# A change to a kernel

A Trainium2 kernel in Tile for eight cores. Each change is traced through the code before it is run; then its result is given, and at the end why.

## The inputs

From the reference program:

~~~python
kernel_name = 'mk_seq_postln_d1_jaxref_r8_56b916'
_drawn_inputs = setup_float32
def setup_float32(seed: int=0):
    np.random.seed(seed)
    _w = jnp.asarray
    def _L0_attn_setup():
        import jax, jax.numpy as jnp
        import numpy as np
        D_MODEL = 256
        N_QUERY = 4
        N_HEAD = 8
        D_HEAD = D_MODEL // (N_QUERY * N_HEAD)
        D_KV = D_HEAD * N_HEAD
        BATCH, SEQ = (2, 256)
        key = jax.random.key(0)
        ks = jax.random.split(key, 5)
        w_scale = 1.0 / np.sqrt(D_MODEL).astype(np.float32)
        x = jax.random.normal(ks[0], (BATCH, SEQ, D_MODEL), jnp.float32)
        Wq = jax.random.normal(ks[1], (D_MODEL, D_MODEL), jnp.float32) * w_scale
        Wk = jax.random.normal(ks[2], (D_KV, D_MODEL), jnp.float32) * w_scale
        Wv = jax.random.normal(ks[3], (D_KV, D_MODEL), jnp.float32) * w_scale
        memory = jax.random.normal(ks[4], (D_KV, D_KV), jnp.float32) * 0.02
        memory_norm = jnp.ones((D_KV, 1), jnp.float32)
        memory_weight = jnp.ones((1,), jnp.float32)
        return dict(x=x, Wq=Wq, Wk=Wk, Wv=Wv, memory=memory, memory_norm=memory_norm, memory_weight=memory_weight)
    _L0_attn_in = _L0_attn_setup()
    def _L0_ffn_setup():
        import jax, jax.numpy as jnp
        import numpy as np
        D_MODEL = 256
        D_EXPERT = 1024
        EPS = 1e-08
        def ternary_quant(w):
            scale = jnp.mean(jnp.abs(w)) + EPS
            q = jnp.clip(jnp.round(w / scale), -1.0, 1.0) * scale
            return w + jax.lax.stop_gradient(q - w)
        key = jax.random.key(0)
        k_x, k_up, k_gate, k_down = jax.random.split(key, 4)
        std_in = 1.0 / np.sqrt(D_MODEL)
        std_exp = 1.0 / np.sqrt(D_EXPERT)
        return {'x': jax.random.normal(k_x, (4, 256, D_MODEL), dtype=jnp.float32), 'W_up': jax.random.normal(k_up, (D_EXPERT, D_MODEL), dtype=jnp.float32) * std_in, 'W_gate': jax.random.normal(k_gate, (D_EXPERT, D_MODEL), dtype=jnp.float32) * std_in, 'W_down': jax.random.normal(k_down, (D_MODEL, D_EXPERT), dtype=jnp.float32) * std_exp}
    _L0_ffn_in = _L0_ffn_setup()
    _d = {'L0_attn_x': _L0_attn_in['x'], 'L0_attn_Wq': _L0_attn_in['Wq'], 'L0_attn_Wk': _L0_attn_in['Wk'], 'L0_attn_Wv': _L0_attn_in['Wv'], 'L0_attn_memory': _L0_attn_in['memory'], 'L0_attn_memory_norm': _L0_attn_in['memory_norm'], 'L0_attn_memory_weight': _L0_attn_in['memory_weight'], 'L0_ffn_W_up': _L0_ffn_in['W_up'], 'L0_ffn_W_gate': _L0_ffn_in['W_gate'], 'L0_ffn_W_down': _L0_ffn_in['W_down']}
    _x0 = _d['L0_attn_x']
    _d['L0_attn_x'] = jax.random.normal(jax.random.fold_in(jax.random.key(0), 1), (2, 1024, 256), dtype=_x0.dtype)
    del _x0
    return _d
def setup_float32(seed=0):
    import zlib
    import numpy as np
    out = dict(_drawn_inputs(seed))
    spreads = {'L0_attn_memory_norm': (1.0, 0.2)}
    factors = {}
    for name, (base, spread) in spreads.items():
        noise = np.random.default_rng([zlib.crc32(name.encode()), seed]).standard_normal(out[name].shape)
        drawn = base * np.exp(spread * noise) if base else spread * noise
        out[name] = jnp.asarray(drawn.astype(out[name].dtype))
    for name, factor in factors.items():
        out[name] = (out[name] * factor).astype(out[name].dtype)
    return out
def setup_inputs():
    return {k: jnp.asarray(v).astype(jnp.bfloat16) for k, v in setup_float32(0).items()}
~~~

## The kernel

This version passes the check below. Lines that stand in the diff are not repeated here, as marked.

~~~python
import concourse.bass as bass
import concourse.tile as tile
from concourse import mybir
from concourse.libnrt import (
    PhysicalAddress,
    get_dma_mask_from_physical,
    logical_to_physical_core_id,
)
from concourse.masks import make_identity
FP32 = mybir.dt.float32
BF16 = mybir.dt.bfloat16
I32 = mybir.dt.int32
ALU = mybir.AluOpType
AF = mybir.ActivationFunctionType
AX = mybir.AxisListType
ENG = mybir.EngineType
NH, NQ, DH, D, T, E = 8, 4, 8, 256, 1024, 1024
# ... lines 18 to 30 stand in the diff
        tc.tile_pool(name="pp", bufs=3) as ppool,
        tc.tile_pool(name="ps_s", bufs=2, space=bass.MemoryType.PSUM) as ps_s,
# ... lines 33 to 349 stand in the diff
            for arm in tc.SwitchCoreId([ENG.Pool, ENG.SP, ENG.Activation]):
                node = arm.pa.node_id
                rank = arm.logical % 8
                root = logical_to_physical_core_id(arm.logical - rank, node, trn_type="TRN2")
                if rank == 0:
                    cc.wait_entry_barrier(synchronizes=[recv[:]])
                    for b in range(2):
                        nc.scalar.dma_start(out=out_v[:, b, 0, :], in_=ytiles[b][:])
                    for b in range(2):
                        total = 0
                        for rr in range(1, 8):
                            src = logical_to_physical_core_id(arm.logical + rr, node, trn_type="TRN2")
                            total += bin(get_dma_mask_from_physical(src, root)).count("1")
                        cc.wait_inc(cc.sems[b], total, acquire=[recv[:, b]])
                        nc.sync.dma_start(out=out_v[:, b, 1:8, :], in_=recv[:, b, 1:8, :])
                else:
                    me = arm.pa.phys
                    pa = PhysicalAddress.from_phys(root, node_id=node)
                    for b in range(2):
                        cc.remote_dma(
                            recv[:, b, rank, :],
                            ytiles[b][:],
                            remote_sem=cc.sems[b],
                            pid=pa.pnc,
                            routing_id=pa.rid,
                            dma_engine_mask=get_dma_mask_from_physical(me, root),
                        )
~~~

## The check

Each version is built for the chip and then run in the instruction-level simulator with its race detector on. The run must end, and the outputs must be finite and agree with the reference within bounds. A version can fail by a data race, a semaphore race, a deadlock, NaN or inf, wrong values, a read of memory that it has not written, or a refusal by the build. The simulator fills memory that was never written with NaN and refuses most reads of bytes that still belong to an earlier tile. Tile gives a tile its slot at its first write; tiles of one tag take their slots in the order in which the code first writes them, while other ready work may be reordered; a deadlock over slots is found when the kernel is built.

## Change 1, to the kernel above

~~~diff
--- before.py
+++ after.py
@@ -18,13 +18,419 @@
 SCALE = float(DH) ** -0.5
 def input_shard_spec():
     return {"L0_attn_x": ("core_a", None, None)}
-def kernel(tc, ins, outs):
-    nc = tc.nc
+def compute(nc, tc, ins, ytiles, cp, wp, ppool, ps_s, ps_o, ps_m):
     x = ins["L0_attn_x"]
-    out = outs[0]
     wq, wk, wv = ins["L0_attn_Wq"], ins["L0_attn_Wk"], ins["L0_attn_Wv"]
     mem, mnorm, mweight = ins["L0_attn_memory"], ins["L0_attn_memory_norm"], ins["L0_attn_memory_weight"]
     wup, wgate, wdown = ins["L0_ffn_W_up"], ins["L0_ffn_W_gate"], ins["L0_ffn_W_down"]
+    V, S, P, G, SP = nc.vector, nc.scalar, nc.tensor, nc.gpsimd, nc.sync
+    xs = cp.tile([128, 4, 2, D], BF16, name="xs")
+    wqs = cp.tile([128, 2, D], BF16, name="wqs")
+    wks = cp.tile([64, D], BF16, name="wks")
+    wvs = cp.tile([64, D], BF16, name="wvs")
+    mem2b = cp.tile([128, 65], BF16, name="mem2b")
+    mw = cp.tile([128, 1], BF16, name="mw")
+    ident = cp.tile([128, 128], BF16, name="ident")
+    wqp = cp.tile([128, 2, NQ, 2, 128], BF16, name="wqp")
+    wkp = cp.tile([128, 2, 2, 128], BF16, name="wkp")
+    va = cp.tile([128, 8, NH, DH + 1], BF16, name="va")
+    ones = cp.tile([128, 128], FP32, name="ones")
+    wut = cp.tile([128, 2, E], BF16, name="wut")
+    wgt = cp.tile([128, 2, E], BF16, name="wgt")
+    wdt = cp.tile([128, 8, D], BF16, name="wdt")
+    S.dma_start(out=wqs[:], in_=wq[:, :].rearrange("(o p) d -> p o d", p=128))
+    S.dma_start(out=wks[:], in_=wk[:, :])
+    S.preload_act_table(AF.Exp)
+    V.memset(wqp[:].bitcast(I32), 0)
+    make_identity(nc, ident[:])
+    G.memset(wkp[:], 0.0)
+    G.dma_start(out=wvs[:], in_=wv[:, :])
+    G.memset(va[:, :, :, DH : DH + 1], 1.0)
+    G.memset(ones[:], 1.0)
+    G.dma_start(out=mw[:], in_=mweight[None, :].to_broadcast([128, 1]))
+    for p0 in (0, 64):
+        G.dma_start(out=mem2b[p0 : p0 + 64, 0:64], in_=mem[:, :])
+        G.dma_start(out=mem2b[p0 : p0 + 64, 64:65], in_=mnorm[:, :])
+    mem2 = cp.tile([128, 65], FP32, name="mem2")
+    G.tensor_copy(mem2[:], mem2b[:])
+    j = SP.partition_id() & 3
+    for c in range(4):
+        off = ((j + c) & 3) * 256
+        SP.dma_start(
+            out=xs[:, c, :, :],
+            in_=x[0, bass.ds(off, 256), :].rearrange("(t p) d -> p t d", p=128),
+        )
+    SP.dma_start_transpose(out=wut[:], in_=wup[:, :])
+    SP.dma_start_transpose(out=wgt[:], in_=wgate[:, :])
+    SP.dma_start_transpose(out=wdt[:], in_=wdown[:, :])
+    wvt = cp.tile([128, 2, 64], BF16, name="wvt")
+    xt = cp.tile([128, 2, T], BF16, name="xt")
+    kp = cp.tile([128, 2, T], BF16, name="kp")
+    qp = cp.tile([128, 2, 2, NQ, 128], BF16, name="qp")
+    h0 = ps_s.tile([128, 1536], FP32, name="h0", tag="s")
+    h1 = ps_s.tile([128, 1536], FP32, name="h1", tag="s")
+    wqT = h0[:, 0:256].bitcast(BF16).rearrange("p (dh q) -> p dh q", dh=2)
+    x0T = h0[:, 512:768].bitcast(BF16).rearrange("p (dh t) -> p dh t", dh=2)
+    k0 = h0[:, 1024:1280]
+    wkvT = h1[:, 0:128].bitcast(BF16).rearrange("p (w dh q) -> p w dh q", w=2, dh=2)
+    q0 = h1[:, 512:1024]
+    for dh in range(2):
+        for o in range(2):
+            P.transpose(
+                wqT[:, dh, o * 128 : (o + 1) * 128], wqs[:, o, dh * 128 : (dh + 1) * 128], ident[:]
+            )
+    wqp_v = wqp[:].rearrange("p dh q g (r i) -> p dh (q g r) i", r=4)
+    wqT_v = wqT.rearrange("p dh (n i) -> p dh n i", i=8)
+    V.tensor_copy(wqp_v[:, 0, :, 0:8], wqT_v[:, 0])
+    S.copy(wqp_v[:, 1, :, 0:8], wqT_v[:, 1])
+    wqc = cp.tile([128, 2, D], BF16, name="wqc")
+    G.tensor_copy(wqc[:].rearrange("p dh (n i) -> p dh n i", i=8), wqp_v[:, :, :, 0:8])
+    for dh in range(2):
+        P.transpose(wkvT[:, 0, dh, :], wks[:, dh * 128 : (dh + 1) * 128], ident[0:64, 0:64])
+    V.tensor_copy(
+        wkp[:].rearrange("p dh g (r i) -> p (dh g r) i", r=4)[:, :, 0:8],
+        wkvT[:, 0].rearrange("p dh (n i) -> p (dh n) i", i=8),
+    )
+    def x_transposes(dst, c, ts):
+        for t in ts:
+            for dh in range(2):
+                P.transpose(
+                    dst[:, dh, t * 128 : (t + 1) * 128],
+                    xs[:, c, t, dh * 128 : (dh + 1) * 128],
+                    ident[:],
+                )
+    def k_proj(dst, g, lo, n):
+        for dh in range(2):
+            P.matmul(dst, wkp[:, dh, g, :], xt[:, dh, lo : lo + n], start=dh == 0, stop=dh == 1)
+    def q_proj(dst, g, b):
+        for q in range(NQ):
+            for dh in range(2):
+                P.matmul(
+                    dst[:, q * 128 : (q + 1) * 128],
+                    wqp[:, dh, q, g, :],
+                    xt[:, dh, b * 128 : (b + 1) * 128],
+                    start=dh == 0,
+                    stop=dh == 1,
+                )
+    def v_proj(dst, c):
+        for t in range(2):
+            for dh in range(2):
+                P.matmul(
+                    dst[:, t * 64 : (t + 1) * 64],
+                    xt[:, dh, (c * 2 + t) * 128 : (c * 2 + t + 1) * 128],
+                    wvt[:, dh, :],
+                    start=dh == 0,
+                    stop=dh == 1,
+                )
+    def v_evac(src, c):
+        V.tensor_copy(
+            va[:, 2 * c : 2 * c + 2, :, 0:8], src.rearrange("p (t h i) -> p t h i", t=2, h=NH)
+        )
+    x_transposes(x0T, 0, (0, 1))
+    S.copy(xt[:, :, 0:128], x0T[:, :, 0:128])
+    V.tensor_copy(xt[:, :, 128:256], x0T[:, :, 128:256])
+    k_proj(k0[:, 0:128], 0, 0, 128)
+    V.tensor_copy(kp[:, 0, 0:128], k0[:, 0:128])
+    q_proj(q0, 0, 0)
+    q0v = q0.rearrange("p (q s) -> p q s", q=NQ)
+    S.copy(qp[:, 0, 0, 0:2, :], q0v[:, 0:2])
+    V.tensor_copy(qp[:, 0, 0, 2:4, :], q0v[:, 2:4])
+    k_proj(k0[:, 128:256], 0, 128, 128)
+    V.tensor_copy(kp[:, 0, 128:256], k0[:, 128:256])
+    order = [(t, h) for t in (0, 1) for h in range(4)] + [(t, h) for t in (0, 1) for h in range(4, 8)]
+    order += [(t, h) for t in range(2, 8) for h in range(NH)]
+    units = [(0, t, h) for t, h in order] + [(1, t, h) for t in range(8) for h in range(NH)]
+    groups = [units[u : u + 3] for u in range(0, len(units), 3)]
+    NG = len(groups)
+    sc, pts, ops = {}, {}, {}
+    def scores(i):
+        sc[i] = ps_s.tile([128, 1536], FP32, name="sps", tag="s")
+        for k, (b, t, h) in enumerate(groups[i]):
+            g, r = h // 4, h % 4
+            P.matmul(
+                sc[i][:, k * 512 : (k + 1) * 512],
+                kp[32 * r : 32 * r + 32, g, t * 128 : (t + 1) * 128],
+                qp[32 * r : 32 * r + 32, g, b, :, :],
+                start=True,
+                stop=True,
+            )
+    def expo(i):
+        n = len(groups[i]) * 512
+        pts[i] = ppool.tile([128, 1536], BF16, name="pt")
+        S.activation(pts[i][:, 0:n], sc[i][:, 0:n], AF.Exp, scale=SCALE)
+    def pv(i):
+        for k, (b, t, h) in enumerate(groups[i]):
+            first = b not in ops
+            if first:
+                ops[b] = ps_o.tile([128, 512], FP32, name="ops", tag="o")
+            for q in range(NQ):
+                o = (q * NH + h) * (DH + 1)
+                P.matmul(
+                    ops[b][:, o : o + DH + 1],
+                    pts[i][:, k * 512 + q * 128 : k * 512 + (q + 1) * 128],
+                    va[:, t, h, :],
+                    start=first and q == 0,
+                    stop=t == 7,
+                    skip_group_check=True,
+                )
+    scores(0)
+    m = ps_m.tile([128, 512], FP32, name="m", tag="m")
+    k_proj(m[:, 0:256], 1, 0, 256)
+    V.tensor_copy(kp[:, 1, 0:256], m[:, 0:256])
+    scores(1)
+    q1 = ps_o.tile([128, 512], FP32, name="q1", tag="o")
+    q_proj(q1, 1, 0)
+    V.tensor_copy(qp[:, 1, 0, :, :], q1[:].rearrange("p (q s) -> p q s", q=NQ))
+    h1b = h1
+    m = ps_m.tile([128, 512], FP32, name="m", tag="m")
+    wvT = m[:, 384:448].bitcast(BF16).rearrange("p (dh q) -> p dh q", dh=2)
+    for dh in range(2):
+        P.transpose(wvT[:, dh, :], wvs[:, dh * 128 : (dh + 1) * 128], ident[0:64, 0:64])
+    V.tensor_copy(wvt[:], wvT)
+    slots = {i: [] for i in range(NG)}
+    def tproj(mm, c):
+        if c < 4:
+            xT = mm[:, 0:256].bitcast(BF16).rearrange("p (dh t) -> p dh t", dh=2)
+            x_transposes(xT, c, (0, 1))
+            V.tensor_copy(xt[:, :, c * 256 : (c + 1) * 256], xT)
+        v_proj(mm[:, 256:384], c - 1)
+        v_evac(mm[:, 256:384], c - 1)
+    tproj(m, 1)
+    def kchunk(c):
+        mm = ps_m.tile([128, 512], FP32, name="m", tag="m")
+        for g in range(2):
+            k_proj(mm[:, g * 256 : (g + 1) * 256], g, c * 256, 256)
+        V.tensor_copy(
+            kp[:, :, c * 256 : (c + 1) * 256], mm[:].rearrange("p (g t) -> p g t", g=2)
+        )
+    def tchunk(c):
+        tproj(ps_m.tile([128, 512], FP32, name="m", tag="m"), c)
+    for c in range(1, 4):
+        slots[2 * c - 2].append(lambda c=c: kchunk(c))
+        slots[2 * c - 1].append(lambda c=c: tchunk(c + 1))
+    def qb(g):
+        mm = ps_m.tile([128, 512], FP32, name="m", tag="m")
+        q_proj(mm, g, 1)
+        V.tensor_copy(qp[:, g, 1, :, :], mm[:].rearrange("p (q s) -> p q s", q=NQ))
+    slots[11].append(lambda: qb(0))
+    slots[13].append(lambda: qb(1))
+    sg = cp.tile([128, 2, 256], FP32, name="sg")
+    qe = cp.tile([128, 2, 256], FP32, name="qe")
+    base = cp.tile([128, 2, D], FP32, name="base")
+    wmix = cp.tile([128, 1], FP32, name="wmix")
+    wcmp = cp.tile([128, 1], FP32, name="wcmp")
+    held = {}
+    def qc():
+        mm = ps_m.tile([128, 512], FP32, name="m", tag="m")
+        held["qc"] = mm
+        for o in range(2):
+            for dh in range(2):
+                P.matmul(
+                    mm[:, o * 256 : (o + 1) * 256],
+                    wqc[:, dh, o * 128 : (o + 1) * 128],
+                    xt[:, dh, 0:256],
+                    start=dh == 0,
+                    stop=dh == 1,
+                )
+    def elu():
+        mm = held["qc"][:].rearrange("p (o s) -> p o s", o=2)
+        th = cp.tile([128, 1], FP32, name="th")
+        S.activation(th[:], mw[:], AF.Tanh, scale=0.5)
+        S.activation(qe[:], mm, AF.Exp)
+        V.tensor_scalar(wmix[:], th[:], 0.5, 0.5, ALU.mult, ALU.add)
+        V.tensor_scalar(wcmp[:], th[:], -0.5, 0.5, ALU.mult, ALU.add)
+        V.tensor_scalar(qe[:], qe[:], 1.0, -1.0, ALU.min, ALU.add)
+        V.scalar_tensor_tensor(sg[:], mm, 0.0, qe[:], ALU.max, ALU.add)
+    def amem(b):
+        mm = ps_m.tile([128, 512], FP32, name="m", tag="m")
+        av = mm[:, 0:260].rearrange("p (q f) -> p q f", q=NQ)
+        for q in range(NQ):
+            p0 = (q % 2) * 64
+            P.matmul(
+                av[:, q, :],
+                sg[p0 : p0 + 64, q // 2, b * 128 : (b + 1) * 128],
+                mem2[p0 : p0 + 64, :],
+                start=True,
+                stop=True,
+            )
+        rd = wp.tile([128, NQ], FP32, name="rd")
+        V.reciprocal(rd[:], av[:, :, 64])
+        V.tensor_scalar(rd[:], rd[:], wmix[:], None, ALU.mult)
+        bv = base[:, b, :].rearrange("p (q f) -> p q f", q=NQ)
+        V.tensor_tensor(bv, av[:, :, 0:64], rd[:].unsqueeze(2).to_broadcast([128, NQ, 64]), ALU.mult)
+        V.tensor_tensor(base[:, b, :], base[:, b, :], xs[:, 0, b, :], ALU.add)
+    slots[7].append(qc)
+    slots[9].append(elu)
+    slots[15].append(lambda: amem(0))
+    slots[17].append(lambda: amem(1))
+    red = cp.tile([128, 12], FP32, name="red")
+    scl = cp.tile([128, 3], FP32, name="scl")
+    thr = cp.tile([128, 3], FP32, name="thr")
+    nthr = cp.tile([128, 3], FP32, name="nthr")
+    hsu = cp.tile([128, 1], FP32, name="hsu")
+    call = cp.tile([128, 1], FP32, name="call")
+    wts = (wut, wgt, wdt)
+    tu = cp.tile([128, 2, E], BF16, name="tu")
+    tg = cp.tile([128, 2, E], BF16, name="tg")
+    td = cp.tile([128, 8, D], BF16, name="td")
+    terns = (tu, tg, td)
+    def flat(t):
+        return t[:].rearrange("p a b -> p (a b)")
+    def abs_piece(k, i):
+        V.tensor_reduce(
+            red[:, k * 4 + i : k * 4 + i + 1],
+            flat(wts[k])[:, i * 512 : (i + 1) * 512],
+            AX.X,
+            ALU.add,
+            apply_absolute_value=True,
+        )
+    for n in range(12):
+        slots[6 + n].append(lambda n=n: abs_piece(n // 4, n % 4))
+    def scales():
+        mm = ps_m.tile([128, 512], FP32, name="m", tag="m")
+        P.matmul(mm[:, 0:12], ones[:], red[:], start=True, stop=True)
+        V.tensor_reduce(scl[:], mm[:, 0:12].rearrange("p (k i) -> p k i", k=3), AX.X, ALU.add)
+        V.tensor_scalar(scl[:], scl[:], 1.0 / (D * E), 1e-8, ALU.mult, ALU.add)
+        V.tensor_scalar(thr[:], scl[:], 0.5, None, ALU.mult)
+        V.tensor_scalar(nthr[:], scl[:], -0.5, None, ALU.mult)
+        V.tensor_copy(hsu[:], thr[:, 0:1])
+        V.tensor_tensor(call[:], scl[:, 1:2], scl[:, 2:3], ALU.mult)
+        V.tensor_tensor(call[:], call[:], hsu[:], ALU.mult)
+    def ternary(k, i):
+        w = flat(wts[k])[:, i * 1024 : (i + 1) * 1024]
+        o = flat(terns[k])[:, i * 1024 : (i + 1) * 1024]
+        neg = wp.tile([128, 1024], BF16, name="neg")
+        V.tensor_scalar(neg[:], w, nthr[:, k : k + 1], None, ALU.is_lt)
+        V.tensor_scalar(o, w, thr[:, k : k + 1], None, ALU.is_gt)
+        V.tensor_tensor(o, o, neg[:], ALU.subtract)
+    slots[18].append(scales)
+    slots[19].append(lambda: ternary(0, 0))
+    slots[19].append(lambda: ternary(0, 1))
+    slots[20].append(lambda: ternary(1, 0))
+    slots[26].append(lambda: ternary(1, 1))
+    slots[27].append(lambda: ternary(2, 0))
+    slots[29].append(lambda: ternary(2, 1))
+    def layernorm(dsts, src, tag):
+        st = wp.tile([128, 6], FP32, name="st" + tag)
+        ag = wp.tile([128, 2], FP32, name="ag" + tag)
+        v = wp.tile([128, 1], FP32, name="v" + tag)
+        w = wp.tile([128, 1], FP32, name="w" + tag)
+        y0 = wp.tile([128, 1], FP32, name="ya" + tag)
+        y1 = wp.tile([128, 1], FP32, name="yb" + tag)
+        y2 = wp.tile([128, 1], FP32, name="yc" + tag)
+        a0 = wp.tile([128, 1], FP32, name="aa" + tag)
+        a1 = wp.tile([128, 1], FP32, name="ab" + tag)
+        V.bn_stats(st[:], src)
+        V.bn_aggr(ag[:], st[:])
+        V.tensor_scalar(v[:], ag[:, 1:2], 1e-5, None, ALU.add)
+        V.tensor_scalar(
+            y0[:].bitcast(I32), v[:].bitcast(I32), -0.5, float(0x5F3759DF), ALU.mult, ALU.add
+        )
+        V.tensor_scalar(w[:], v[:], 0.0625, None, ALU.mult)
+        V.scalar_tensor_tensor(a0[:], y0[:], v[:], y0[:], ALU.mult, ALU.mult)
+        V.scalar_tensor_tensor(y1[:], a0[:], -3.0, y0[:], ALU.add, ALU.mult)
+        V.scalar_tensor_tensor(a1[:], y1[:], w[:], y1[:], ALU.mult, ALU.mult)
+        V.scalar_tensor_tensor(y2[:], a1[:], -0.75, y1[:], ALU.add, ALU.mult)
+        for d in dsts:
+            V.tensor_scalar(d, src, ag[:, 0:1], y2[:], ALU.subtract, ALU.mult)
+    class Tail:
+        def __init__(self, b):
+            self.b = b
+            self.t = {}
+        def norm1(self):
+            rec = wp.tile([128, NQ * NH], FP32, name="rec")
+            ov = ops[self.b][:, 0:288].rearrange("p (n e) -> p n e", e=DH + 1)
+            V.reciprocal(rec[:], ov[:, :, DH])
+            xr = wp.tile([128, D], FP32, name="xr")
+            V.scalar_tensor_tensor(
+                xr[:].rearrange("p (n i) -> p n i", i=DH),
+                ov[:, :, 0:DH],
+                wcmp[:],
+                rec[:].unsqueeze(2).to_broadcast([128, NQ * NH, DH]),
+                ALU.mult,
+                ALU.mult,
+            )
+            V.tensor_tensor(xr[:], xr[:], base[:, self.b, :], ALU.add)
+            self.x1 = wp.tile([128, D], FP32, name="x1")
+            self.x1b = wp.tile([128, D], BF16, name="x1b")
+            layernorm([self.x1b[:], self.x1[:]], xr[:], "a")
+        def trans(self):
+            tps = ps_m.tile([128, 512], FP32, name="m", tag="m")
+            tv = tps[:, 0:128].bitcast(BF16)
+            for dh in range(2):
+                P.transpose(
+                    tv[:, dh * 128 : (dh + 1) * 128], self.x1b[:, dh * 128 : (dh + 1) * 128], ident[:]
+                )
+            self.x1t = wp.tile([128, 2, 128], BF16, name="x1t")
+            V.tensor_copy(self.x1t[:], tv.rearrange("p (a s) -> p a s", a=2))
+            self.hid = wp.tile([128, 8, 128], BF16, name="hid")
+        def up(self, e0, n, pool):
+            if pool is ps_m:
+                f = ps_m.tile([128, 512], FP32, name="m", tag="m")
+                u, g = f[:, 0 : n * 128], f[:, 256 : 256 + n * 128]
+            else:
+                f = ps_s.tile([128, 1536], FP32, name="sps", tag="s")
+                u, g = f[:, 0 : n * 128], f[:, 512 : 512 + n * 128]
+            for dst, w in ((u, tu), (g, tg)):
+                for k in range(n):
+                    for dh in range(2):
+                        P.matmul(
+                            dst[:, k * 128 : (k + 1) * 128],
+                            w[:, dh, (e0 + k) * 128 : (e0 + k + 1) * 128],
+                            self.x1t[:, dh, :],
+                            start=dh == 0,
+                            stop=dh == 1,
+                        )
+            self.t[e0] = (n, u, g)
+        def act(self, e0):
+            n, u, g = self.t[e0]
+            t = wp.tile([128, 512], FP32, name="t")
+            tv = t[:, 0 : n * 128]
+            S.activation(tv, u, AF.Tanh, scale=hsu[:])
+            V.scalar_tensor_tensor(tv, tv, 1.0, u, ALU.add, ALU.mult)
+            V.tensor_tensor(
+                self.hid[:, e0 : e0 + n, :].rearrange("p a s -> p (a s)"), tv, g, ALU.mult
+            )
+        def down(self, ks):
+            if 0 in ks:
+                self.dps = ps_m.tile([128, 512], FP32, name="m", tag="m")
+            for k in ks:
+                P.matmul(
+                    self.dps[:, 0:256], self.hid[:, k, :], td[:, k, :], start=k == 0, stop=k == 7
+                )
+        def norm2(self):
+            z = wp.tile([128, D], FP32, name="z")
+            V.scalar_tensor_tensor(
+                z[:], self.dps[:, 0:256], call[:], self.x1[:], ALU.mult, ALU.add
+            )
+            layernorm([ytiles[self.b][:]], z[:], "b")
+    ta, tb = Tail(0), Tail(1)
+    slots[21].append(ta.norm1)
+    slots[25].append(ta.trans)
+    for n in range(4):
+        slots[26 + 2 * n].append(lambda n=n: ta.up(2 * n, 2, ps_m))
+        slots[28 + 2 * n].insert(0, lambda n=n: ta.act(2 * n))
+    slots[36].append(lambda: ta.down(range(0, 4)))
+    slots[37].append(lambda: ta.down(range(4, 8)))
+    slots[37].append(ta.norm2)
+    for i in range(NG):
+        expo(i)
+        if i + 2 < NG:
+            scores(i + 2)
+        pv(i)
+        for f in slots[i]:
+            f()
+    tb.norm1()
+    tb.trans()
+    for e0 in (0, 4):
+        tb.up(e0, 4, ps_s)
+    for e0 in (0, 4):
+        tb.act(e0)
+        tb.down(range(e0, e0 + 4))
+    tb.norm2()
+def kernel(tc, ins, outs):
+    nc = tc.nc
+    out = outs[0]
     with (
         tc.tile_pool(name="const", bufs=1) as cp,
         tc.tile_pool(name="work", bufs=2) as wp,
@@ -33,317 +439,10 @@
         tc.tile_pool(name="ps_o", bufs=1, space=bass.MemoryType.PSUM) as ps_o,
         tc.tile_pool(name="ps_m", bufs=1, space=bass.MemoryType.PSUM) as ps_m,
     ):
-        nc.scalar.preload_act_table(AF.Exp)
-        xs = cp.tile([128, 4, 2, D], BF16, name="xs")
-        wqs = cp.tile([128, 2, D], BF16, name="wqs")
-        wks = cp.tile([64, D], BF16, name="wks")
-        wvs = cp.tile([64, D], BF16, name="wvs")
-        pid = nc.sync.partition_id()
-        j = pid & 3
-        nc.scalar.dma_start(out=wqs[:], in_=wq[:, :].rearrange("(o p) d -> p o d", p=128))
-        nc.scalar.dma_start(out=wks[:], in_=wk[:, :])
-        for c in range(4):
-            off = ((j + c) & 3) * 256
-            nc.sync.dma_start(
-                out=xs[:, c, :, :],
-                in_=x[0, bass.ds(off, 256), :].rearrange("(t p) d -> p t d", p=128),
-            )
-        nc.scalar.dma_start(out=wvs[:], in_=wv[:, :])
-        mems = cp.tile([64, 65], BF16, name="mems")
-        nc.gpsimd.dma_start(out=mems[:, 0:64], in_=mem[:, :])
-        nc.gpsimd.dma_start(out=mems[:, 64:65], in_=mnorm[:, :])
-        mw = cp.tile([128, 1], BF16, name="mw")
-        nc.gpsimd.dma_start(out=mw[:], in_=mweight[None, :].to_broadcast([128, 1]))
-        ident = cp.tile([128, 128], BF16, name="ident")
-        make_identity(nc, ident[:])
-        wqp = cp.tile([128, 2, 2, NQ, 128], BF16, name="wqp")
-        wkp = cp.tile([128, 2, 2, 128], BF16, name="wkp")
-        va = cp.tile([128, 8, NH, DH + 1], BF16, name="va")
-        nc.vector.memset(wqp[:].bitcast(I32), 0)
-        nc.gpsimd.memset(wkp[:], 0.0)
-        nc.gpsimd.memset(va[:], 1.0)
-        ones = cp.tile([128, 128], FP32, name="ones")
-        nc.gpsimd.memset(ones[:], 1.0)
-        wut = cp.tile([128, 2, E], BF16, name="wut")
-        wgt = cp.tile([128, 2, E], BF16, name="wgt")
-        wdt = cp.tile([128, 8, D], BF16, name="wdt")
-        nc.sync.dma_start_transpose(out=wut[:], in_=wup[:, :])
-        nc.sync.dma_start_transpose(out=wgt[:], in_=wgate[:, :])
-        nc.sync.dma_start_transpose(out=wdt[:], in_=wdown[:, :])
-        wvt = cp.tile([128, 2, 64], BF16, name="wvt")
-        wps = ps_s.tile([128, 3072], BF16, name="wps", tag="s")
-        wps2 = wps[:, 0:512].rearrange("p (dh q) -> p dh q", dh=2)
-        for dh in range(2):
-            for o in range(2):
-                nc.tensor.transpose(
-                    wps2[:, dh, o * 128 : (o + 1) * 128],
-                    wqs[:, o, dh * 128 : (dh + 1) * 128],
-                    ident[:],
-                )
-        wqp_v = wqp[:].rearrange("p dh g q (r i) -> p dh g q r i", r=4)
-        for dh in range(2):
-            src = wps2[:, dh, :].rearrange("p (q g r i) -> p g q r i", q=4, g=2, r=4)
-            for g in range(2):
-                if g == 0:
-                    nc.vector.tensor_copy(wqp_v[:, dh, g, :, :, 0:8], src[:, g])
-                else:
-                    nc.scalar.copy(wqp_v[:, dh, g, :, :, 0:8], src[:, g])
-        wps3 = wps[:, 1024:1280].rearrange("p (w dh q) -> p w dh q", w=2, dh=2)
-        for w, wt in ((0, wks), (1, wvs)):
-            for dh in range(2):
-                nc.tensor.transpose(
-                    wps3[:, w, dh, :], wt[:, dh * 128 : (dh + 1) * 128], ident[0:64, 0:64]
-                )
-        wkp_v = wkp[:].rearrange("p dh g (r i) -> p dh g r i", r=4)
-        for dh in range(2):
-            nc.vector.tensor_copy(
-                wkp_v[:, dh, :, :, 0:8],
-                wps3[:, 0, dh, :].rearrange("p (g r i) -> p g r i", g=2, r=4),
-            )
-        nc.vector.tensor_copy(wvt[:], wps3[:, 1])
-        th = cp.tile([128, 1], FP32, name="th")
-        wmix = cp.tile([128, 1], FP32, name="wmix")
-        wcmp = cp.tile([128, 1], FP32, name="wcmp")
-        nc.scalar.activation(th[:], mw[:], AF.Tanh, scale=0.5)
-        nc.vector.tensor_scalar(wmix[:], th[:], 0.5, 0.5, ALU.mult, ALU.add)
-        nc.vector.tensor_scalar(wcmp[:], th[:], -0.5, 0.5, ALU.mult, ALU.add)
-        xt = cp.tile([128, 2, T], BF16, name="xt")
-        kp = cp.tile([128, 2, T], BF16, name="kp")
-        qp = cp.tile([128, 2, 2, NQ, 128], BF16, name="qp")
-        sg = cp.tile([128, 2, 2, NQ, 128], FP32, name="sg")
-        qe = cp.tile([128, 2, NQ, 2, 128], FP32, name="qe")
-        vps = ps_m.tile([128, 8, 64], FP32, name="vps", tag="m")
-        for c in range(4):
-            xps = ps_s.tile([128, 3072], BF16, name="xps", tag="s")
-            xv = xps[:, 0:512].rearrange("p (dh t) -> p dh t", dh=2)
-            for t in range(2):
-                for dh in range(2):
-                    nc.tensor.transpose(
-                        xv[:, dh, t * 128 : (t + 1) * 128],
-                        xs[:, c, t, dh * 128 : (dh + 1) * 128],
-                        ident[:],
-                    )
-            nc.vector.tensor_copy(xt[:, :, c * 256 : (c + 1) * 256], xv)
-            kps = ps_s.tile([128, 1536], FP32, name="kps", tag="s")
-            for g in range(2):
-                for dh in range(2):
-                    nc.tensor.matmul(
-                        kps[:, g * 256 : (g + 1) * 256],
-                        wkp[:, dh, g, :],
-                        xt[:, dh, c * 256 : (c + 1) * 256],
-                        start=dh == 0,
-                        stop=dh == 1,
-                    )
-            nc.vector.tensor_copy(
-                kp[:, :, c * 256 : (c + 1) * 256],
-                kps[:, 0:512].rearrange("p (g t) -> p g t", g=2),
-            )
-            if c == 0:
-                for g in range(2):
-                    qps = ps_s.tile([128, 1536], FP32, name="qps", tag="s")
-                    qv = qps[:, 0:1024].rearrange("p (q b s) -> p q b s", q=NQ, b=2)
-                    for q in range(NQ):
-                        for dh in range(2):
-                            nc.tensor.matmul(
-                                qv[:, q, :, :],
-                                wqp[:, dh, g, q, :],
-                                xt[:, dh, 0:256],
-                                start=dh == 0,
-                                stop=dh == 1,
-                            )
-                    for b in range(2):
-                        nc.vector.tensor_copy(qp[:, g, b, :, :], qv[:, :, b, :])
-                    nc.scalar.activation(qe[:, g], qv, AF.Exp)
-                    nc.vector.tensor_scalar(qe[:, g], qe[:, g], 1.0, -1.0, ALU.min, ALU.add)
-                    for b in range(2):
-                        nc.vector.scalar_tensor_tensor(
-                            sg[:, g, b], qv[:, :, b, :], 0.0, qe[:, g, :, b, :], ALU.max, ALU.add
-                        )
-            for t in range(2):
-                tt = c * 2 + t
-                for dh in range(2):
-                    nc.tensor.matmul(
-                        vps[:, tt, :],
-                        xt[:, dh, tt * 128 : (tt + 1) * 128],
-                        wvt[:, dh, :],
-                        start=dh == 0,
-                        stop=dh == 1,
-                    )
-        nc.vector.tensor_scalar(
-            va[:, :, :, 0:8],
-            vps[:].rearrange("p t (h i) -> p t h i", h=NH),
-            wcmp[:],
-            None,
-            ALU.mult,
-        )
-        sel = cp.tile([64, 2, 128], BF16, name="sel")
-        nc.gpsimd.memset(sel[:], 0.0)
-        nc.gpsimd.tensor_copy(
-            sel[:].rearrange("p g (r i) -> p g r i", r=4)[:, :, :, 0:8],
-            ident[0:64, 0:64].rearrange("p (g r i) -> p g r i", g=2, r=4),
-        )
-        memp = cp.tile([128, 2, 65], FP32, name="memp")
-        mps = ps_m.tile([128, 512], FP32, name="mps", tag="m")
-        for g in range(2):
-            nc.tensor.matmul(mps[:, g * 65 : g * 65 + 65], sel[:, g, :], mems[:], start=True, stop=True)
-        nc.vector.tensor_copy(memp[:], mps[:, 0:130].rearrange("p (g f) -> p g f", g=2))
-        base = cp.tile([128, 2, D], FP32, name="base")
-        for b in range(2):
-            aps = ps_m.tile([128, 512], FP32, name="aps", tag="m")
-            av = aps[:, 0:260].rearrange("p (q f) -> p q f", q=NQ)
-            for q in range(NQ):
-                for g in range(2):
-                    nc.tensor.matmul(
-                        av[:, q, :], sg[:, g, b, q, :], memp[:, g, :], start=g == 0, stop=g == 1
-                    )
-            rd = wp.tile([128, NQ], FP32, name="rd")
-            nc.vector.reciprocal(rd[:], av[:, :, 64])
-            nc.vector.tensor_scalar(rd[:], rd[:], wmix[:], None, ALU.mult)
-            bv = base[:, b, :].rearrange("p (q f) -> p q f", q=NQ)
-            nc.vector.tensor_tensor(
-                bv, av[:, :, 0:64], rd[:].unsqueeze(2).to_broadcast([128, NQ, 64]), ALU.mult
-            )
-            nc.vector.tensor_tensor(base[:, b, :], base[:, b, :], xs[:, 0, b, :], ALU.add)
-        scl = cp.tile([128, 3], FP32, name="scl")
-        thr = cp.tile([128, 3], FP32, name="thr")
-        nthr = cp.tile([128, 3], FP32, name="nthr")
-        tern = []
-        for k, (wt, n) in enumerate(((wut, "tu"), (wgt, "tg"), (wdt, "td"))):
-            red = wp.tile([128, 1], FP32, name="red")
-            nc.vector.tensor_reduce(red[:], wt[:], AX.XY, ALU.add, apply_absolute_value=True)
-            sps = ps_m.tile([128, 512], FP32, name="sps", tag="m")
-            nc.tensor.matmul(sps[:, 0:1], ones[:], red[:], start=True, stop=True)
-            nc.vector.tensor_scalar(
-                scl[:, k : k + 1], sps[:, 0:1], 1.0 / (D * E), 1e-8, ALU.mult, ALU.add
-            )
-            nc.vector.tensor_scalar(thr[:, k : k + 1], scl[:, k : k + 1], 0.5, None, ALU.mult)
-            nc.vector.tensor_scalar(nthr[:, k : k + 1], scl[:, k : k + 1], -0.5, None, ALU.mult)
-            tw = cp.tile(list(wt.shape), BF16, name=n)
-            neg = wp.tile([128, 2048], BF16, name="neg")
-            nv = neg[:].rearrange("p (a b) -> p a b", a=wt.shape[1])
-            nc.vector.tensor_scalar(tw[:], wt[:], thr[:, k : k + 1], None, ALU.is_gt)
-            nc.vector.tensor_scalar(nv, wt[:], nthr[:, k : k + 1], None, ALU.is_lt)
-            nc.vector.tensor_tensor(tw[:], tw[:], nv, ALU.subtract)
-            tern.append(tw)
-        tu, tg, td = tern
-        hsu = cp.tile([128, 1], FP32, name="hsu")
-        call = cp.tile([128, 1], FP32, name="call")
-        nc.vector.tensor_scalar(hsu[:], scl[:, 0:1], 0.5, None, ALU.mult)
-        nc.vector.tensor_tensor(call[:], scl[:, 1:2], scl[:, 2:3], ALU.mult)
-        nc.vector.tensor_tensor(call[:], call[:], hsu[:], ALU.mult)
-        def rstd_of(var, tag):
-            v = wp.tile([128, 1], FP32, name="rv" + tag)
-            y = wp.tile([128, 1], FP32, name="ry" + tag)
-            a = wp.tile([128, 1], FP32, name="ra" + tag)
-            nc.vector.tensor_scalar(v[:], var, 1e-5, None, ALU.add)
-            nc.vector.tensor_scalar(
-                y[:].bitcast(I32), v[:].bitcast(I32), 1, None, ALU.logical_shift_right
-            )
-            nc.vector.tensor_scalar(
-                y[:].bitcast(I32), y[:].bitcast(I32), -1.0, float(0x5F3759DF), ALU.mult, ALU.add
-            )
-            for _ in range(3):
-                nc.vector.scalar_tensor_tensor(a[:], y[:], v[:], y[:], ALU.mult, ALU.mult)
-                nc.vector.tensor_scalar(a[:], a[:], -0.5, 1.5, ALU.mult, ALU.add)
-                nc.vector.tensor_tensor(y[:], y[:], a[:], ALU.mult)
-            return y
-        def layernorm(dst, src, tag):
-            st = wp.tile([128, 6], FP32, name="st" + tag)
-            ag = wp.tile([128, 2], FP32, name="ag" + tag)
-            nc.vector.bn_stats(st[:], src)
-            nc.vector.bn_aggr(ag[:], st[:])
-            r = rstd_of(ag[:, 1:2], tag)
-            nc.vector.tensor_scalar(dst, src, ag[:, 0:1], r[:], ALU.subtract, ALU.mult)
         recv = cp.tile([128, 2, 8, D], BF16, name="recv")
-        ytiles = []
-        def tail(b, ops, wide):
-            rec = wp.tile([128, NQ * NH], FP32, name="rec")
-            ov = ops[:, 0:288].rearrange("p (n e) -> p n e", e=DH + 1)
-            nc.vector.reciprocal(rec[:], ov[:, :, DH])
-            xr = wp.tile([128, D], FP32, name="xr")
-            nc.vector.tensor_tensor(
-                xr[:].rearrange("p (n i) -> p n i", i=DH),
-                ov[:, :, 0:DH],
-                rec[:].unsqueeze(2).to_broadcast([128, NQ * NH, DH]),
-                ALU.mult,
-            )
-            nc.vector.tensor_tensor(xr[:], xr[:], base[:, b, :], ALU.add)
-            x1 = wp.tile([128, D], FP32, name="x1")
-            layernorm(x1[:], xr[:], "a")
-            x1b = wp.tile([128, D], BF16, name="x1b")
-            nc.vector.tensor_copy(x1b[:], x1[:])
-            tps = ps_m.tile([128, 1024], BF16, name="tps", tag="m")
-            for dh in range(2):
-                nc.tensor.transpose(
-                    tps[:, dh * 128 : (dh + 1) * 128], x1b[:, dh * 128 : (dh + 1) * 128], ident[:]
-                )
-            x1t = wp.tile([128, 2, 128], BF16, name="x1t")
-            nc.vector.tensor_copy(x1t[:], tps[:, 0:256].rearrange("p (a s) -> p a s", a=2))
-            hid = wp.tile([128, 8, 128], BF16, name="hid")
-            n = 4 if wide else 2
-            for e0 in range(0, 8, n):
-                if wide:
-                    f = ps_s.tile([128, 1536], FP32, name="fps", tag="s")
-                    u, g = f[:, 0:512], f[:, 512:1024]
-                else:
-                    f = ps_m.tile([128, 512], FP32, name="fpm", tag="m")
-                    u, g = f[:, 0:256], f[:, 256:512]
-                for dst, w in ((u, tu), (g, tg)):
-                    for k in range(n):
-                        for dh in range(2):
-                            nc.tensor.matmul(
-                                dst[:, k * 128 : (k + 1) * 128],
-                                w[:, dh, (e0 + k) * 128 : (e0 + k + 1) * 128],
-                                x1t[:, dh, :],
-                                start=dh == 0,
-                                stop=dh == 1,
-                            )
-                t = wp.tile([128, n * 128], FP32, name="t%d" % n)
-                nc.scalar.activation(t[:], u, AF.Tanh, scale=hsu[:])
-                nc.vector.scalar_tensor_tensor(t[:], t[:], 1.0, u, ALU.add, ALU.mult)
-                nc.vector.tensor_tensor(
-                    hid[:, e0 : e0 + n, :].rearrange("p a s -> p (a s)"), t[:], g, ALU.mult
-                )
-            dps = ps_m.tile([128, 512], FP32, name="dps", tag="m")
-            for k in range(8):
-                nc.tensor.matmul(
-                    dps[:, 0:256], hid[:, k, :], td[:, k, :], start=k == 0, stop=k == 7
-                )
-            z = wp.tile([128, D], FP32, name="z")
-            nc.vector.scalar_tensor_tensor(z[:], dps[:, 0:256], call[:], x1[:], ALU.mult, ALU.add)
-            y = cp.tile([128, D], BF16, name="y%d" % b)
-            layernorm(y[:], z[:], "b")
-            ytiles.append(y)
-        for b in range(2):
-            ops = ps_o.tile([128, 512], FP32, name="ops", tag="o")
-            units = [(t, h) for t in range(8) for h in range(NH)]
-            for u0 in range(0, len(units), 3):
-                grp = units[u0 : u0 + 3]
-                n = len(grp)
-                sps = ps_s.tile([128, 1536], FP32, name="sps", tag="s")
-                for k, (t, h) in enumerate(grp):
-                    g, r = h // 4, h % 4
-                    nc.tensor.matmul(
-                        sps[:, k * 512 : (k + 1) * 512],
-                        kp[32 * r : 32 * r + 32, g, t * 128 : (t + 1) * 128],
-                        qp[32 * r : 32 * r + 32, g, b, :, :],
-                        start=True,
-                        stop=True,
-                    )
-                pt = ppool.tile([128, 1536], BF16, name="pt")
-                nc.scalar.activation(pt[:, 0 : n * 512], sps[:, 0 : n * 512], AF.Exp, scale=SCALE)
-                for k, (t, h) in enumerate(grp):
-                    for q in range(NQ):
-                        o = (q * NH + h) * (DH + 1)
-                        nc.tensor.matmul(
-                            ops[:, o : o + DH + 1],
-                            pt[:, k * 512 + q * 128 : k * 512 + (q + 1) * 128],
-                            va[:, t, h, :],
-                            start=(t == 0 and h == 0 and q == 0),
-                            stop=(t == 7),
-                            skip_group_check=True,
-                        )
-            tail(b, ops, b == 1)
+        ytiles = [cp.tile([128, D], BF16, name="y%d" % b) for b in range(2)]
+        with tc.manual_schedule(engines={ENG.PE, ENG.Activation, ENG.DVE, ENG.Pool, ENG.SP}):
+            compute(nc, tc, ins, ytiles, cp, wp, ppool, ps_s, ps_o, ps_m)
         out_v = out[:, :, :].flatten_outer_dims().rearrange("(r b p) d -> p b r d", b=2, p=128)
         with tc.collective(replica_groups=[list(range(8))], shared_outs=[recv[:]], sems=2) as cc:
             masks = {}
~~~

### Trace

1. Hunks in order.
 - Hunk 1 moves the work into `compute`. `wqp` becomes [dh, q, g, 128]. New names are `mem2b`, `mem2`, `wqc`, `h0`, `h1`, `red` and 1024-wide `neg`; `sg` and `qe` become [128, 2, 256]. `sel` and `memp` go. Attention becomes 43 groups of three units with `slots[i]` callbacks. PSUM tags stay `s` (2 slots of 3 banks), `o` (1 bank) and `m` (1 bank).
 - Hunk 2 deletes the old body, allocates `ytiles` early and runs `compute` inside `tc.manual_schedule` over five engines. The collective keeps its code.

2. PSUM space: 2×3+1+1 = 8 banks, which is all eight. SBUF holds a few 4 KiB weight tiles, 8 KiB of `recv` and small tiles, far below 208 KiB.

3. Prologue banks. `h0` holds `wqT` at columns 0:256 (bank 0), `x0T` at 512:768 (bank 1) and `k0` at 1024:1280 (bank 2). `h1` holds `wkvT` in bank 0 and `q0` in bank 1. Bitcast counts: 256 fp32 give 512 bf16 = 2×256, and 128 fp32 give 256 = 2·2·64. Only `wkvT[:, 0]` is read, and only that half is written.

4. Layouts. `wqp_v` merges (q g r) with strides 256, 128 and 32, 32 entries, against `wqT_v` with n = q·8+h; h = g·4+r agrees. `wqc` copies the first 8 of each 32 back, so it is dense in feature order q·64+h·8+i. In `qc`, output partition p of half o is feature o·128+p, so q = 2o + p//64. `amem` reads `sg[p0:p0+64, q//2, ...]` with `p0 = (q % 2) * 64`, which selects that q. `mem2` carries the memory in both halves, all 65 columns filled by the two DMAs per half. The values are right.

5. Are K, V and Q ready when read? Group 0 is t=0, h=0..2; group 1 reaches (1,1); both use g=0. Group 2 holds (0,4), needing g=1; `scores(2)` is issued at i=0, after the `q1` copy. Unit 16 (t=2) lies in group 5, scored at i=3; `kchunk(1)` ran in slot 0. Unit 32 (t=4) lies in group 10, scored at i=8; `kchunk(2)` ran in slot 2. `tchunk(4)` at slot 5 evacuates V chunk 3 well before t=6. Unit 64 (b=1) is in group 21, scored at i=19; `qb` ran at 11 and 13. The last group has two units, and `expo` reads 1024 columns, all written.

6. The `m` bank: `qc` allocates at slot 7 and `elu` reads at 9, while slot 8 has only `abs_piece`. `qb` takes it at 11 and 13, `amem` at 15 and 17, `scales` at 18, `trans` at 25. `up(0)` at 26 is consumed by `act(0)`, put first in slot 28 by `insert(0, ...)`, before `up(2)`. The last `act` is in slot 34 and `down` begins at 36. No tile is overtaken.

7. Tag `o` has one slot. Group 21 holds unit 63 (b=0), then 64 and 65 (b=1). `pv(21)` first writes `ops[1]` before `ta.norm1` in `slots[21]` is traced. Is that a cycle? PE finishes unit 63, then waits for `ops[0]` to be freed. `norm1` runs on DVE and reads `ops[0]`, `wcmp` (slot 9) and `base` (slots 15 and 17). DVE work ahead of it, `ternary(1, 0)` included, needs no later matmul. So DVE proceeds and frees the bank. With order kept per engine there is no cycle; a global order would be one, and the printed lines do not show how `manual_schedule` treats that.

8. Accumulation bits: `start=first and q == 0` is set only on the first matmul into each `ops[b]`. The Trainium skill's PSUM page says it clears the whole bank over the written quadrants; M=128 covers all four. Later columns overwrite first and then add.

9. `layernorm`: y1 = (a0−3)·y0 is −2 times the Newton step. a1 = y1²·v/16 is a quarter of the usual product, and (a1−0.75)·y1 gives −0.5(a−3)·y. Two correct steps suffice for bf16 output. `wcmp` leaves `va` and enters `norm1`, so the factor is applied once; the ones column stays unscaled as before.

10. Row tiles. The scores use `kp[32 * r : 32 * r + 32, ...]`, but each unit writes its own 512-column bank, so neighbours in one group never share a bank; reuse waits on `expo`. In `amem` every q writes `av[:, q, :]`, columns 65q..65q+64 of one `m` bank, across 128 partitions. Trip q=0 uses SBUF rows 0–63, q=1 rows 64–127, q=2 rows 0–63, q=3 rows 64–127. Consecutive matmuls therefore sit in different row tiles and write the same bank and quadrants.

11. Does anything order q=0 against q=1? The loop has four PE matmuls with no reader between them, so no semaphore comes from another engine. Program order on PE is all there is. The Trainium skill's TensorE page says matmuls in distinct row groups run concurrently, starting about 4 ns apart. The Trainium skill's PSUM page says two writes from different row tiles of one tiling mode into one bank × quadrant collide, and that software must separate them. Disjoint columns do not help, as the collision is per bank × quadrant. Tile gives two TensorE instructions queue order only, which does not cover row tiles. Nothing in `amem` closes this.

12. The removed code avoided it: the old `memp` used all 128 rows (`sg[:, g, b, q, :]`), so no two row tiles met in a bank. The 64-row `wks` and `wvs` transposes use rows 0–63 only; the `wvs` ones overlap the rows of the full 128-row matmuls that share their bank and do not form disjoint tiles, and the `wks` ones are alone in bank 0 of `h1`.

13. Remaining places. Engine legality: Pool touches SBUF only (`wqc`, `mem2`, memsets); each vector instruction has at most one PSUM tensor input. `hsu`, `thr`, `wmix` and `wcmp` are written before their readers. DMA transposes are all on SP. `ytiles` are written by `norm2` and read by the collective under Tile's tracking.

14. Forecast: values, slots and space hold. The slot-`o` handover of step 7 is a lesser risk. The unordered row-tile writes in `amem` are the fault expected, on every schedule, as a PSUM bank conflict. The doubt is whether the checker reports two PE writes that sit in one queue.

Verdict before the run: it fails with a data race (chance of passing: 46 in 100).

### Result

The version failed with a data race.

~~~text
concourse.bass_interp.WorkerRaceCondition: Worker process crashed during simulation: 1 (exit code 1), 2 (exit code 1), 3 (exit code 1), 4 (exit code 1), 5 (exit code 1), 6 (exit code 1), 7 (exit code 1), 8 (exit code 1)
Worker 1 raised bass_rust.PsumBankConflict: PSUM bank conflict (core 0): PE WRITE(m_624) and the earlier PE WRITE(m_624) both use PSUM bank 7, partitions 0-31, and nothing orders them: the earlier instruction is PE instruction #681 and engine PE is only synchronized with PE instructions through #620. PSUM collision: two Tensor Engine matmuls from different row tiles (stationary operands at SBUF partitions 0 and 64, tiling mode 64x128) write the same PSUM bank quadrant (partitions 0-127 and 0-127) without ordering. The PE array runs different row tiles of one tiling mode concurrently; on trn2 t [cut]
Prior Instruction I-625 :  PE Matmult wait:S[DVE_88]>=33 out=[dt.float32@m_624_set:[[512, 128], [1, 65]]] in=[dt.float32@mem2_148_set:[[65, 64], [1, 65]], dt.float32@sg_234_set:[[512, 64], [1, 128]]] start_tensor_calc=True stop_tensor_calc=True tile_size=(64, 128) tile_position=(0, 0)  layer=timed_kernel
Current Instruction I-626 :  PE Matmult out=[dt.float32@m_624_set+65:[[512, 128], [1, 65]]] in=[dt.float32@mem2_148_set+4160:[[65, 64], [1, 65]], dt.float32@sg_234_set+32768:[[512, 64], [1, 128]]] start_tensor_calc=True stop_tensor_calc=True tile_size=(64, 128) tile_position=(64, 0)  layer=timed_kernel
Prior Instruction Traceback:
File "kernel.py", line 445, in kernel
compute(nc, tc, ins, ytiles, cp, wp, ppool, ps_s, ps_o, ps_m)
File "kernel.py", line 422, in compute
f()
File "kernel.py", line 264, in <lambda>
slots[15].append(lambda: amem(0))
File "kernel.py", line 249, in amem
P.matmul(
E
~~~

## Trying a fix

Steps 10 and 11 found this: I-625 and I-626 are `amem(0)`'s q=0 and q=1, at SBUF partitions 0 and 64, both writing `m_624` in bank 7. Zero-padding `mem2` to full 128-row contractions removes the row tiles in both `amem` calls, with no extra bank.

~~~diff
--- before.py
+++ after.py
@@ -29,5 +29,5 @@
     wks = cp.tile([64, D], BF16, name="wks")
     wvs = cp.tile([64, D], BF16, name="wvs")
-    mem2b = cp.tile([128, 65], BF16, name="mem2b")
+    mem2b = cp.tile([128, 2, 65], BF16, name="mem2b")
     mw = cp.tile([128, 1], BF16, name="mw")
     ident = cp.tile([128, 128], BF16, name="ident")
@@ -49,8 +49,9 @@
     G.memset(ones[:], 1.0)
     G.dma_start(out=mw[:], in_=mweight[None, :].to_broadcast([128, 1]))
-    for p0 in (0, 64):
-        G.dma_start(out=mem2b[p0 : p0 + 64, 0:64], in_=mem[:, :])
-        G.dma_start(out=mem2b[p0 : p0 + 64, 64:65], in_=mnorm[:, :])
-    mem2 = cp.tile([128, 65], FP32, name="mem2")
+    G.memset(mem2b[:], 0.0)
+    for r in range(2):
+        G.dma_start(out=mem2b[r * 64 : r * 64 + 64, r, 0:64], in_=mem[:, :])
+        G.dma_start(out=mem2b[r * 64 : r * 64 + 64, r, 64:65], in_=mnorm[:, :])
+    mem2 = cp.tile([128, 2, 65], FP32, name="mem2")
     G.tensor_copy(mem2[:], mem2b[:])
     j = SP.partition_id() & 3
@@ -246,9 +247,8 @@
         av = mm[:, 0:260].rearrange("p (q f) -> p q f", q=NQ)
         for q in range(NQ):
-            p0 = (q % 2) * 64
             P.matmul(
                 av[:, q, :],
-                sg[p0 : p0 + 64, q // 2, b * 128 : (b + 1) * 128],
-                mem2[p0 : p0 + 64, :],
+                sg[:, q // 2, b * 128 : (b + 1) * 128],
+                mem2[:, q % 2, :],
                 start=True,
                 stop=True,
~~~

All four matmuls now contract 128 rows, so no two row tiles meet in bank 7. The other half of `sg` is finite and meets zeros, so each sum is unchanged. The four DMAs wait for the memset, and the 128-partition copy waits for them. Space grows by 390 bytes per partition. The remaining risk is a later fault that the conflict hid. Chance of passing: 85 in 100.

The patched version passed the check.

The pass confirms that, with 128-row contractions, the check finds no conflict in either `amem` call, and that the slot `o` handover of step 7 hid no fault; the patched version was not run on a chip. It cures the fault and adds no wait between the four matmuls. It gives up the 64-row contraction: half of each product is with zeros. Even and odd q in two successive `m` tiles would be another repair.

## Why change 1 failed

The deciding rule is the one that step 11 takes from the PSUM page, and the message states it too: two TensorE writes from different row tiles of one tiling mode into one bank and quadrant must be ordered by software, and queue order does not do that. Before the change, full-height `sg` and `memp` operands protected these writes. A run on the chip would fail as well: the page measures error 1004 at four or more fp32 columns per matmul, and these write 65.

The trace in hindsight. The forecast was right, and by the real cause. Steps 10 and 11 decided it, and step 12 holds for `amem`.

Step 14's doubt, "whether the checker reports two PE writes that sit in one queue", is settled: it does.

Step 7 rested partly on unseen behaviour of `manual_schedule`. The program was built and simulated, so that handover gave no build deadlock, and the patched version keeps it and passes.

Step 1 slips on details that decide nothing: `red` and `neg` are not new names, since the old body had both in other shapes, and of the 43 groups the last has two units, as step 5 says.

To carry over. When a matmul over 128 partitions is split into matmuls over fewer rows, such as 64-row halves or 32-row strips, check whether two from different row tiles of one tiling mode write the same PSUM bank and a common quadrant with nothing but program order on PE between them; disjoint columns and that order do not separate them.
